# A change to a kernel

A Trainium2 kernel in raw Bass. Each change is traced through the code before it is run; then its result is given, and at the end why.

## The inputs

From the reference program:

~~~python
kernel_name = 'mk_xattn_ffn_d1_seqx_r2_39a11a'
~~~

The reference program's inputs, by name, type and shape:

~~~text
x: float32 [16, 512, 512]
ctx_1024: float32 [16, 512, 512]
L0_ffn_w_gate: float32 [2048, 512]
L0_ffn_w_up: float32 [2048, 512]
L0_ffn_w_down: float32 [512, 2048]
~~~

## The kernel

This version passes the check below.

~~~python
import concourse.bass as bass
from concourse import mybir
from contextlib import ExitStack
import numpy as np
B, S, H = 16, 512, 512
INNER = 2048
P = 128
CH = S // P
NT = B * CH
HEADS, HD = 16, 32
GR = H // P
HPG = P // HD
NC = INNER // 512
KB = INNER // P
EPS = 1e-5
QMAX = 127.0
MAGIC = 12582912.0
LAG = 6
WPARTS = 4
BODY = 8
class Tile:
    def __init__(self, i, k):
        self.i, self.k = i, k
    def __add__(self, d):
        return Tile(self.i, self.k + d)
    def __sub__(self, d):
        return Tile(self.i, self.k - d)
    def exists(self):
        return self.i is not None or 0 <= self.k < NT
    def chunk(self):
        return self.k % CH
    def of(self, per_body, here):
        return here if self.i is None else self.i * per_body + here
    def times(self, a, b):
        return self.of(BODY * a, a * self.k + b)
    def uses(self, ring, each):
        return self.of(BODY // ring * each, each * (self.k // ring))
    def states(self, b):
        return self.of((CH - 1) * BODY // CH, (CH - 1) * (self.k // CH) + b)
FIRST = 3
LOOPS = (NT - 1 - LAG - 1 - FIRST + 1) // BODY
def wait(eng, sem, value):
    if isinstance(value, int) and value <= 0:
        return
    eng.wait_ge(sem, value)
def steps(eng, one, end=NT + 1):
    for s in range(-LAG - 1, FIRST):
        one(Tile(None, s))
    with eng.Fori(0, LOOPS) as i:
        for u in range(FIRST, FIRST + BODY):
            one(Tile(i, u))
    for s in range(FIRST + BODY * LOOPS, end):
        one(Tile(None, s))
def retention_bitffn_kernel(nc, x, ctx_in, w_gate_t, w_up_t, w_down_t, tables, causal, out):
    fp32, bf16 = mybir.dt.float32, mybir.dt.bfloat16
    ALU, ACT, AX = mybir.AluOpType, mybir.ActivationFunctionType, mybir.AxisListType
    ctx = ExitStack()
    with ctx:
        def sb(name, shape, dt=fp32):
            return ctx.enter_context(nc.sbuf_tensor(name, shape, dt))
        def sem(name):
            return ctx.enter_context(nc.semaphore(name))
        tab = sb("tab", [P, 4, CH, H])
        QCOS, QSIN, KCOS, KSIN = range(4)
        causal_sb = sb("causal_sb", [P, 512])
        ident = sb("ident", [P, P])
        identb = sb("identb", [P, P], bf16)
        ones = sb("ones", [P, P])
        neghalf = sb("neghalf", [P, 1])
        eps = sb("eps", [P, 1])
        wgu = sb("wgu", [P, 2, GR, INNER], bf16)
        wg, wu = wgu[:, 0], wgu[:, 1]
        ffn = sb("ffn", [P, 4 * INNER])
        stage_up = sb("stage_up", [P, 4 * INNER])
        wd = stage_up[:, 0:2 * INNER].bitcast(bf16).rearrange("p (k n) -> p k n", k=KB)
        wsum = sb("wsum", [P, 3 * WPARTS])
        wtot = sb("wtot", [P, 3])
        wmean = sb("wmean", [P, 3])
        winv = sb("winv", [P, 3])
        wdq = sb("wdq", [P, 3])
        x_sb = sb("x_sb", [P, 4, H])
        c_sb = sb("c_sb", [P, 4, H])
        xn = sb("xn", [P, H])
        qr = sb("qr", [P, H])
        kr = sb("kr", [P, 2, H])
        qtmp = sb("qtmp", [P, H])
        ktmp = sb("ktmp", [P, H])
        qT = sb("qT", [P, 2, H])
        kT = sb("kT", [P, 2, H])
        sm = sb("sm", [P, HPG, 512])
        st = sb("st", [P, GR, P])
        oT = sb("oT", [P, H])
        x2 = sb("x2", [P, 8, H])
        xn2 = sb("xn2", [P, H])
        xq = sb("xq", [P, H], bf16)
        xqT = sb("xqT", [P, 8, GR, P], bf16)
        bn1 = sb("bn1", [P, 6])
        mv1 = sb("mv1", [P, 2, 2])
        ve1 = sb("ve1", [P, 1])
        rstd1 = sb("rstd1", [P, 2])
        bn2 = sb("bn2", [P, 6])
        mv2 = sb("mv2", [P, 2, 2])
        ve2 = sb("ve2", [P, 1])
        rstd2 = sb("rstd2", [P, 2])
        amax = sb("amax", [P, 1])
        amaxc = sb("amaxc", [P, 8])
        ainv = sb("ainv", [P, 1])
        aqs = sb("aqs", [P, 1])
        sg = sb("sg", [P, 4])
        su = sb("su", [P, 4])
        pr = ffn[:, 0:4096].rearrange("p (b n) -> p b n", b=2)
        yb = ffn[:, 4096:5120].rearrange("p (b n) -> p b n", b=2)
        gs = ffn[:, 5120:6144].rearrange("p (b n) -> p b n", b=2)
        hq = ffn[:, 6144:7168].bitcast(bf16)
        hqT = ffn[:, 7168:8192].bitcast(bf16).rearrange("p (k n) -> p k n", k=KB)
        pm = sb("pm", [P, NC])
        pmax = sb("pmax", [P, 1])
        hm = sb("hm", [P, 1])
        hinv = sb("hinv", [P, 1])
        hqs = sb("hqs", [P, 1])
        so = sb("so", [P, 4])
        bank = [ctx.enter_context(nc.psum_tensor(f"bank{n}", [P, 512], fp32)) for n in range(8)]
        GATE_BANK, UP_BANK = [0, 2, 1, 0], [1, 0, 2, 1]
        xqT_ps = bank[2][:, 0:256].bitcast(bf16)
        total_ps = bank[2][:, 256:256 + WPARTS]
        dn_ps = bank[3]
        sc_ps = bank[4:8]
        st_ps, oT_ps = bank[4], bank[5]
        hT_ps = bank[7][:, :].bitcast(bf16)
        x_loaded = [sem(f"x_loaded{n}") for n in range(4)]
        c_loaded = [sem(f"c_loaded{n}") for n in range(4)]
        ktab_loaded = [sem(f"ktab_loaded{n}") for n in range(CH)]
        qtab_loaded = [sem(f"qtab_loaded{n}") for n in range(CH)]
        causal_loaded = sem("causal_loaded")
        w_loaded = [[sem(f"w_loaded{n}_{q}") for q in range(WPARTS)] for n in range(3)]
        out_stored = [sem(f"out_stored{n}") for n in range(2)]
        consts_set = sem("consts_set")
        w_summed = sem("w_summed")
        w_total = sem("w_total")
        w_small = sem("w_small")
        w_rounded = sem("w_rounded")
        w_narrowed = sem("w_narrowed")
        w_ready = sem("w_ready")
        bn1_done, mv1_done = sem("bn1_done"), sem("mv1_done")
        ve1_done, rstd1_done = sem("ve1_done"), sem("rstd1_done")
        xn_done = sem("xn_done")
        k_products, k_rotated = sem("k_products"), sem("k_rotated")
        q_products, q_rotated = sem("q_products"), sem("q_rotated")
        q_transposed, k_transposed = sem("q_transposed"), sem("k_transposed")
        qT_copied, kT_copied = sem("qT_copied"), sem("kT_copied")
        scores_done, masked = sem("scores_done"), sem("masked")
        state_product, state_updated, state_zeroed = sem("state_product"), sem("state_updated"), sem("state_zeroed")
        attn_done, attn_copied, attn_natural = sem("attn_done"), sem("attn_copied"), sem("attn_natural")
        x2_done, bn2_done, mv2_done = sem("x2_done"), sem("bn2_done"), sem("mv2_done")
        ve2_done, rstd2_done = sem("ve2_done"), sem("rstd2_done")
        xn2_done, amax_done, amaxc_done = sem("xn2_done"), sem("amax_done"), sem("amaxc_done")
        ainv_done, aqs_done, x_rounded = sem("ainv_done"), sem("aqs_done"), sem("x_rounded")
        gu_scales = sem("gu_scales")
        xq_done, xq_transposed, xqT_copied = sem("xq_done"), sem("xq_transposed"), sem("xqT_copied")
        gate_done, up_done = sem("gate_done"), sem("up_done")
        silu_done, prod_done, pm_done = sem("silu_done"), sem("prod_done"), sem("pm_done")
        pmax_done, hm_done, hinv_done, hqs_done = sem("pmax_done"), sem("hm_done"), sem("hinv_done"), sem("hqs_done")
        h_rounded, hq_done = sem("h_rounded"), sem("hq_done")
        h_transposed, hqT_copied = sem("h_transposed"), sem("hqT_copied")
        down_done, y_done = sem("down_done"), sem("y_done")
        x_tiles = x.rearrange("b (c p) h -> (b c) p h", p=P)
        c_tiles = ctx_in.rearrange("b (c p) h -> (b c) p h", p=P)
        out_tiles = out.rearrange("b (c p) h -> (b c) p h", p=P)
        flat = "p k n -> p (k n)"
        GATE, UP, DOWN = range(3)
        weights = [(w_gate_t.rearrange("(k p) n -> p k n", p=P), ffn[:, :], wg.rearrange(flat)),
                   (w_up_t.rearrange("(k p) n -> p k n", p=P), stage_up[:, :], wu.rearrange(flat)),
                   (w_down_t.rearrange("(k p) n -> p k n", p=P), ffn[:, :], wd.rearrange(flat))]
        WCOL = 4 * INNER // WPARTS
        SUM, ROUND = range(2)
        PREPARE = [[(SUM, GATE, 0), (SUM, GATE, 1), (SUM, GATE, 2), (SUM, GATE, 3)],
                   [(SUM, UP, 0), (SUM, UP, 1), (ROUND, GATE, 0), (ROUND, GATE, 1)],
                   [(SUM, UP, 2), (SUM, UP, 3), (ROUND, GATE, 2), (ROUND, GATE, 3)],
                   [(SUM, DOWN, 0), (SUM, DOWN, 1), (ROUND, UP, 0), (ROUND, UP, 1)],
                   [(SUM, DOWN, 2), (SUM, DOWN, 3), (ROUND, UP, 2), (ROUND, UP, 3)],
                   [(ROUND, DOWN, 0), (ROUND, DOWN, 1), (ROUND, DOWN, 2), (ROUND, DOWN, 3)]]
        assert len(PREPARE) == LAG
        def early(s):
            return s.i is None and s.k < 0
        def preparation(s, q):
            return PREPARE[s.k + LAG][q] if early(s) and s.k >= -LAG else (None, None, None)
        def scaling(s):
            return (s.k + LAG) // 2 if early(s) and (s.k + LAG) % 2 == 1 and s.k >= -LAG else None
        def narrowing(s):
            last = [part for part in PREPARE[s.k + LAG - 1] if part[0] == ROUND] if early(s) and s.k > -LAG else []
            return last + ([part for part in PREPARE[-1] if part[0] == ROUND] if s.i is None and s.k == -1 else [])
        def attn_bank(n):
            return bank[0] if early(n - LAG + 1) else bank[6]
        def qk_banks(n):
            return (bank[1], bank[3]) if n.i is None and n.k <= LAG else (bank[4], bank[5])
        block = ctx.enter_context(nc.Block())
        @block.sync
        def _(sp):
            def load_x(n):
                wait(sp, x2_done, n.times(1, -3))
                sp.dma_start(x_sb[:, n.k % 4, :], x_tiles[n.times(1, 0)]).then_inc(x_loaded[n.k % 4], 16)
            def load_ctx(n):
                wait(sp, attn_done, n.times(1, -3))
                sp.dma_start(c_sb[:, n.k % 4, :], c_tiles[n.times(1, 0)]).then_inc(c_loaded[n.k % 4], 16)
            def load_tables(c, first, loaded):
                sp.dma_start(tab[:, first:first + 2, c, :],
                             tables[first:first + 2, P * c:P * (c + 1), :].rearrange("t p h -> p t h"))\
                  .then_inc(loaded[c], 16)
            def load_weight(m, parts):
                src, stage, _ = weights[m]
                k, n = src.shape[1:]
                for q in parts:
                    if m == DOWN:
                        sp.wait_ge(w_narrowed, GATE * WPARTS + q + 1)
                    sp.dma_start(stage[:, q * WCOL:(q + 1) * WCOL].rearrange("p (k n) -> p k n", n=n),
                                 src[:, q * k // WPARTS:(q + 1) * k // WPARTS, :]).then_inc(w_loaded[m][q], 16)
            def step(s):
                n, t = s + LAG + 1, s - 2
                if n.exists():
                    load_ctx(n)
                    if s.i is None and n.k < CH:
                        load_tables(n.k, KCOS, ktab_loaded)
                    load_x(n)
                    if s.i is None and n.k < CH:
                        load_tables(n.k, QCOS, qtab_loaded)
                if s.i is None and n.k == 0:
                    sp.dma_start(causal_sb[:, :], causal).then_inc(causal_loaded, 16)
                if s.i is None and n.k == 1:
                    load_weight(GATE, range(WPARTS))
                if s.i is None and n.k == 2:
                    load_weight(UP, range(WPARTS))
                if s.i is None and n.k == 5:
                    load_weight(DOWN, (0, 1))
                if s.i is None and n.k == 6:
                    load_weight(DOWN, (2, 3))
                if t.exists():
                    wait(sp, y_done, t.times(1, 1))
                    sp.dma_start(out_tiles[t.times(1, 0)], yb[:, t.k % 2, :]).then_inc(out_stored[t.k % 2], 16)
            steps(sp, step, NT + 2)
            for slot in range(2):
                sp.wait_ge(out_stored[slot], 16 * NT // 2)
        @block.gpsimd
        def _(pool):
            g = nc.gpsimd
            g.memset(ident[:, :], 0.0).then_inc(consts_set, 1)
            g.memset(ones[:, :], 1.0).then_inc(consts_set, 1)
            g.memset(neghalf[:, :], -0.5).then_inc(consts_set, 1)
            g.memset(eps[:, :], EPS).then_inc(consts_set, 1)
            g.memset(st[:, :, :], 0.0).then_inc(consts_set, 1)
            pool.wait_ge(consts_set, 5)
            g.affine_select(out=ident[:, :], in_=ident[:, :], compare_op=ALU.not_equal, fill=1.0, base=0,
                            pattern=[[-1, P]], channel_multiplier=1).then_inc(consts_set, 1)
            pool.wait_ge(consts_set, 6)
            g.tensor_copy(identb[:, :], ident[:, :]).then_inc(consts_set, 1)
            def rstd(n, mv_done, mv, ve, ve_done, r, r_done):
                slot = n.k % 2
                wait(pool, mv_done, n.times(1, 1))
                g.tensor_tensor(ve[:, :], mv[:, slot, 1:2], eps[:, :], ALU.add).then_inc(ve_done, 1)
                wait(pool, ve_done, n.times(1, 1))
                g.tensor_tensor(r[:, slot:slot + 1], ve[:, :], neghalf[:, :], ALU.pow).then_inc(r_done, 1)
            def rotate(n, src, dst, tmp, cos, sin, products, rotated):
                pairs = lambda a: a.rearrange("p (i two) -> p i two", two=2)
                c = n.chunk()
                g.tensor_tensor(dst, src, tab[:, cos, c, :], ALU.mult).then_inc(products, 1)
                g.tensor_tensor(pairs(tmp), pairs(src)[:, :, ::-1], pairs(tab[:, sin, c, :]),
                                ALU.mult).then_inc(products, 1)
                wait(pool, products, n.times(2, 2))
                g.tensor_tensor(dst, dst, tmp, ALU.add).then_inc(rotated, 1)
            def rotate_k(n):
                slot = n.k % 4
                wait(pool, c_loaded[slot], n.uses(4, 16) + 16)
                wait(pool, attn_done, n.times(1, -1))
                if n.i is None and n.k < CH:
                    pool.wait_ge(ktab_loaded[n.k], 16)
                rotate(n, c_sb[:, slot, :], kr[:, n.k % 2, :], ktmp[:, :], KCOS, KSIN, k_products, k_rotated)
            def rotate_q(n):
                wait(pool, xn_done, n.times(1, 1))
                wait(pool, q_transposed, n.times(1, 0))
                if n.i is None and n.k < CH:
                    pool.wait_ge(qtab_loaded[n.k], 16)
                rotate(n, xn[:, :], qr[:, :], qtmp[:, :], QCOS, QSIN, q_products, q_rotated)
            def step(s):
                n = s + LAG
                if (n + 1).exists():
                    rotate_k(n + 1)
                if (n - 1).exists():
                    rstd(n - 1, mv2_done, mv2, ve2, ve2_done, rstd2, rstd2_done)
                if (n + 1).exists():
                    rotate_q(n + 1)
                if (n + 2).exists():
                    rstd(n + 2, mv1_done, mv1, ve1, ve1_done, rstd1, rstd1_done)
            rstd(Tile(None, 0), mv1_done, mv1, ve1, ve1_done, rstd1, rstd1_done)
            steps(pool, step)
        @block.scalar
        def _(act):
            a = nc.scalar
            def copy_qk(n):
                q_ps, k_ps = qk_banks(n)
                wait(act, q_transposed, n.times(1, 1))
                wait(act, attn_done, n.times(1, -1))
                a.activation(qT[:, n.k % 2, :], q_ps[:, :], ACT.Copy).then_inc(qT_copied, 1)
                wait(act, k_transposed, n.times(1, 1))
                a.activation(kT[:, n.k % 2, :], k_ps[:, :], ACT.Copy).then_inc(kT_copied, 1)
            def copy_attn(n):
                wait(act, attn_done, n.times(1, 1))
                wait(act, attn_natural, n.times(1, 0))
                a.activation(oT[:, :], oT_ps[:, :], ACT.Copy).then_inc(attn_copied, 1)
            def convert_x(n):
                wait(act, x_rounded, n.times(1, 1))
                wait(act, xq_transposed, n.times(1, 0))
                a.activation(xq[:, :], xn2[:, :], ACT.Copy, bias=-MAGIC).then_inc(xq_done, 1)
            def copy_xqT(n):
                wait(act, xq_transposed, n.times(1, 1))
                wait(act, up_done, n.times(4, -28))
                a.activation(xqT[:, n.k % 8, :, :].rearrange("p k n -> p (k n)"), xqT_ps,
                             ACT.Copy).then_inc(xqT_copied, 1)
            def silu(t, c):
                wait(act, gate_done, t.times(4, c + 1))
                if c == 0:
                    wait(act, gu_scales, t.times(2, 2))
                wait(act, prod_done, t.times(4, c - 1))
                a.activation(gs[:, c % 2, :], bank[GATE_BANK[c]][:, :], ACT.Silu,
                             scale=sg[:, t.k % 4:t.k % 4 + 1]).then_inc(silu_done, 1)
            def convert_h(t, half):
                wait(act, h_rounded, t.times(2, half + 1))
                wait(act, h_transposed, t.times(2, half - 1))
                a.activation(hq[:, 1024 * half:1024 * (half + 1)],
                             pr[:, t.k % 2, 1024 * half:1024 * (half + 1)], ACT.Copy,
                             bias=-MAGIC).then_inc(hq_done, 1)
            def copy_hT(t, half):
                wait(act, h_transposed, t.times(2, half + 1))
                wait(act, down_done, t.times(1, 0))
                a.activation(hqT[:, 8 * half:8 * (half + 1), :].rearrange("p k n -> p (k n)"), hT_ps,
                             ACT.Copy).then_inc(hqT_copied, 1)
            def prepare_weight(s, q):
                what, m, q = preparation(s, q)
                if m is None:
                    return
                _, stage, dst = weights[m]
                cols = slice(q * WCOL, (q + 1) * WCOL)
                if what == SUM:
                    act.wait_ge(w_loaded[m][q], 16)
                    wait(act, w_summed, m * WPARTS + q)
                    a.activation(x2[:, 6:8, :].rearrange("p b n -> p (b n)").bitcast(bf16), stage[:, cols], ACT.Abs,
                                 accum_out=wsum[:, m * WPARTS + q:m * WPARTS + q + 1]).then_inc(w_summed, 1)
                else:
                    act.wait_ge(w_small, 4 * m + 4)
                    a.activation(stage[:, cols], stage[:, cols], ACT.Copy, scale=winv[:, m:m + 1],
                                 bias=MAGIC).then_inc(w_rounded, 1)
            def early_step(s):
                n = s + LAG
                prepare_weight(s, 0)
                prepare_weight(s, 1)
                if (n - 1).exists():
                    convert_x(n - 1)
                    copy_xqT(n - 1)
                copy_qk(n + 1)
                prepare_weight(s, 2)
                if n.exists():
                    copy_attn(n)
                prepare_weight(s, 3)
            def step(s):
                if early(s):
                    return early_step(s)
                n = s + LAG
                if s.exists():
                    silu(s, 0)
                if n.exists() and not early(s - 1):
                    copy_qk(n)
                if (s - 1).exists():
                    copy_hT(s - 1, 0)
                if s.exists():
                    silu(s, 1)
                if (s - 1).exists():
                    copy_hT(s - 1, 1)
                if s.exists():
                    silu(s, 2)
                if (n - 1).exists():
                    convert_x(n - 1)
                if s.exists():
                    silu(s, 3)
                if (n - 1).exists():
                    copy_xqT(n - 1)
                if s.exists():
                    convert_h(s, 0)
                if n.exists():
                    copy_attn(n)
                if s.exists():
                    convert_h(s, 1)
            steps(act, step)
        @block.vector
        def _(dve):
            v = nc.vector
            def ln1_stats(n):
                slot = n.k % 4
                wait(dve, x_loaded[slot], n.uses(4, 16) + 16)
                v.bn_stats(bn1[:, :], x_sb[:, slot, :]).then_inc(bn1_done, 1)
            def ln1_wait(n):
                wait(dve, bn1_done, n.times(1, 1))
            def ln1_aggregate(n):
                v.bn_aggr(mv1[:, n.k % 2, :], bn1[:, :]).then_inc(mv1_done, 1)
            def ln1_apply(n):
                m = n.k % 2
                wait(dve, rstd1_done, n.times(1, 1))
                wait(dve, q_rotated, n.times(1, 0))
                v.tensor_scalar(xn[:, :], x_sb[:, n.k % 4, :], mv1[:, m, 0:1], rstd1[:, m:m + 1],
                                ALU.subtract, ALU.mult).then_inc(xn_done, 1)
            def mask_scores(n):
                if n.i is None and n.k == 0:
                    dve.wait_ge(causal_loaded, 16)
                wait(dve, scores_done, n.times(1, 1))
                wait(dve, attn_done, n.times(1, 0))
                for j in range(HPG):
                    v.tensor_tensor(sm[:, j, :], sc_ps[j][:, :], causal_sb[:, :], ALU.mult).then_inc(masked, 1)
            def update_state(n):
                c = n.chunk()
                if c == CH - 1:
                    return
                wait(dve, state_product, n.states(c + 1))
                wait(dve, attn_done, n.times(1, 1))
                for j in range(HPG):
                    r = slice(HD * j, HD * (j + 1))
                    new = st_ps[r, :].rearrange("p (g n) -> p g n", g=GR)[:, :, r]
                    if c == 0:
                        ins = v.tensor_copy(st[r, :, r], new)
                    else:
                        ins = v.tensor_tensor(st[r, :, r], new, st[r, :, r], ALU.add)
                ins.then_inc(state_updated, 1)
            def residual_stats(n):
                slot = n.k % 8
                wait(dve, attn_natural, n.times(1, 1))
                v.tensor_tensor(x2[:, slot, :], attn_bank(n)[:, :], x_sb[:, n.k % 4, :], ALU.add).then_inc(x2_done, 1)
                wait(dve, x2_done, n.times(1, 1))
                v.bn_stats(bn2[:, :], x2[:, slot, :]).then_inc(bn2_done, 1)
            def ln2_wait(n):
                wait(dve, bn2_done, n.times(1, 1))
            def ln2_aggregate(n):
                v.bn_aggr(mv2[:, n.k % 2, :], bn2[:, :]).then_inc(mv2_done, 1)
            def quantise_x(n):
                m, slot = n.k % 2, n.k % 8
                wait(dve, rstd2_done, n.times(1, 1))
                wait(dve, xq_done, n.times(1, 0))
                v.tensor_scalar(xn2[:, :], x2[:, slot, :], mv2[:, m, 0:1], rstd2[:, m:m + 1],
                                ALU.subtract, ALU.mult).then_inc(xn2_done, 1)
                wait(dve, xn2_done, n.times(1, 1))
                v.tensor_reduce(amax[:, :], xn2[:, :], AX.X, ALU.max, apply_absolute_value=True).then_inc(amax_done, 1)
                wait(dve, amax_done, n.times(1, 1))
                v.tensor_scalar(amaxc[:, slot:slot + 1], amax[:, :], 1e-5, None, ALU.max).then_inc(amaxc_done, 1)
                wait(dve, amaxc_done, n.times(1, 1))
                v.reciprocal(ainv[:, :], amaxc[:, slot:slot + 1]).then_inc(ainv_done, 1)
                wait(dve, ainv_done, n.times(1, 1))
                v.tensor_scalar(aqs[:, :], ainv[:, :], QMAX, None, ALU.mult).then_inc(aqs_done, 1)
                wait(dve, aqs_done, n.times(1, 1))
                v.tensor_scalar(xn2[:, :], xn2[:, :], aqs[:, :], MAGIC, ALU.mult, ALU.add).then_inc(x_rounded, 1)
            def scales(n):
                slot, of = n.k % 4, n.k % 8
                v.tensor_scalar(sg[:, slot:slot + 1], amaxc[:, of:of + 1], wdq[:, GATE:GATE + 1], None,
                                ALU.mult).then_inc(gu_scales, 1)
                v.tensor_scalar(su[:, slot:slot + 1], amaxc[:, of:of + 1], wdq[:, UP:UP + 1], None,
                                ALU.mult).then_inc(gu_scales, 1)
            def product(t, c):
                wait(dve, up_done, t.times(4, c + 1))
                wait(dve, silu_done, t.times(4, c + 1))
                if c == 0:
                    wait(dve, hq_done, t.times(2, -2))
                cols = pr[:, t.k % 2, 512 * c:512 * (c + 1)]
                v.tensor_tensor(cols, bank[UP_BANK[c]][:, :], gs[:, c % 2, :], ALU.mult).then_inc(prod_done, 1)
                wait(dve, prod_done, t.times(4, c + 1))
                v.tensor_reduce(pm[:, c:c + 1], cols, AX.X, ALU.max, apply_absolute_value=True).then_inc(pm_done, 1)
            def quantise_h(t):
                slot = t.k % 4
                wait(dve, pm_done, t.times(4, 4))
                v.tensor_reduce(pmax[:, :], pm[:, :], AX.X, ALU.max).then_inc(pmax_done, 1)
                wait(dve, gu_scales, t.times(2, 2))
                wait(dve, pmax_done, t.times(1, 1))
                v.tensor_scalar(hm[:, :], pmax[:, :], su[:, slot:slot + 1], 1e-5, ALU.mult, ALU.max).then_inc(hm_done, 1)
                wait(dve, hm_done, t.times(1, 1))
                v.reciprocal(hinv[:, :], hm[:, :]).then_inc(hinv_done, 1)
                v.tensor_scalar(so[:, slot:slot + 1], hm[:, :], wdq[:, DOWN:DOWN + 1], None, ALU.mult)
                wait(dve, hinv_done, t.times(1, 1))
                v.tensor_scalar(hqs[:, :], hinv[:, :], su[:, slot:slot + 1], QMAX, ALU.mult, ALU.mult).then_inc(hqs_done, 1)
                wait(dve, hqs_done, t.times(1, 1))
                for half in range(2):
                    cols = pr[:, t.k % 2, 1024 * half:1024 * (half + 1)]
                    v.tensor_scalar(cols, cols, hqs[:, :], MAGIC, ALU.mult, ALU.add).then_inc(h_rounded, 1)
            def finish(t):
                wait(dve, down_done, t.times(1, 1))
                wait(dve, out_stored[t.k % 2], t.uses(2, 16))
                v.scalar_tensor_tensor(out=yb[:, t.k % 2, :], in0=dn_ps[:, :], scalar=so[:, t.k % 4:t.k % 4 + 1],
                                       in1=x2[:, t.k % 8, :], op0=ALU.mult, op1=ALU.add).then_inc(y_done, 1)
            def scale_weight(s):
                m = scaling(s)
                if m is None:
                    return
                one, before = slice(m, m + 1), 4 * m
                dve.wait_ge(w_total, m + 1)
                v.reduce_sum(wtot[:, one], total_ps, AX.X).then_inc(w_small, 1)
                dve.wait_ge(w_small, before + 1)
                v.tensor_scalar(wmean[:, one], wtot[:, one], 1.0 / (H * INNER), 1e-5, ALU.mult, ALU.max).then_inc(w_small, 1)
                dve.wait_ge(w_small, before + 2)
                v.tensor_scalar(wdq[:, one], wmean[:, one], 1.0 / QMAX, None, ALU.mult).then_inc(w_small, 1)
                v.reciprocal(winv[:, one], wmean[:, one]).then_inc(w_small, 1)
            def narrow_weight(m, q):
                _, stage, dst = weights[m]
                cols, part = slice(q * WCOL, (q + 1) * WCOL), m * WPARTS + q + 1
                dve.wait_ge(w_rounded, part)
                v.tensor_scalar(dst[:, cols], stage[:, cols], MAGIC, 1.0, ALU.subtract, ALU.min).then_inc(w_narrowed, 1)
                dve.wait_ge(w_narrowed, part)
                v.tensor_scalar(dst[:, cols], dst[:, cols], -1.0, None, ALU.max).then_inc(w_ready, 1)
            def step(s):
                n = s + LAG
                if (n + 1).exists():
                    ln1_apply(n + 1)
                if s.exists():
                    product(s, 0)
                if (n - 1).exists():
                    residual_stats(n - 1)
                    ln2_wait(n - 1)
                if s.exists():
                    product(s, 1)
                if (n - 1).exists():
                    ln2_aggregate(n - 1)
                scale_weight(s)
                if (n + 2).exists():
                    ln1_stats(n + 2)
                    ln1_wait(n + 2)
                if (n - 1).exists():
                    quantise_x(n - 1)
                if (n + 2).exists():
                    ln1_aggregate(n + 2)
                if (s + 1).exists():
                    scales(s + 1)
                if s.exists():
                    product(s, 2)
                if n.exists():
                    mask_scores(n)
                for _, m, q in narrowing(s):
                    narrow_weight(m, q)
                if s.exists():
                    product(s, 3)
                    quantise_h(s)
                if (s - 1).exists():
                    finish(s - 1)
                if n.exists():
                    update_state(n)
            dve.wait_ge(consts_set, 7)
            ln1_stats(Tile(None, 0))
            ln1_wait(Tile(None, 0))
            ln1_aggregate(Tile(None, 0))
            steps(dve, step)
        @block.tensor
        def _(pe):
            mm = nc.tensor.matmul
            def transpose_qk(n):
                q_ps, k_ps = qk_banks(n)
                wait(pe, q_rotated, n.times(1, 1))
                if q_ps is bank[4]:
                    wait(pe, masked, n.times(4, 0))
                    wait(pe, state_updated, (n - 1).states(min((n - 1).chunk(), 2) + 1))
                else:
                    wait(pe, qT_copied, n.times(1, 0))
                for g in range(GR):
                    last = nc.tensor.transpose(q_ps[:, P * g:P * (g + 1)], qr[:, P * g:P * (g + 1)], ident[:, :])
                last.then_inc(q_transposed, 1)
                wait(pe, k_rotated, n.times(1, 1))
                if k_ps is bank[5]:
                    wait(pe, attn_copied, n.times(1, 0))
                else:
                    wait(pe, kT_copied, n.times(1, 0))
                for g in range(GR):
                    last = nc.tensor.transpose(k_ps[:, P * g:P * (g + 1)], kr[:, n.k % 2, P * g:P * (g + 1)],
                                               ident[:, :])
                last.then_inc(k_transposed, 1)
            def transpose_attn(n):
                wait(pe, attn_copied, n.times(1, 1))
                if attn_bank(n) is bank[6]:
                    wait(pe, masked, n.times(4, 4))
                else:
                    wait(pe, x2_done, n.times(1, 0))
                for g in range(GR):
                    last = nc.tensor.transpose(attn_bank(n)[:, P * g:P * (g + 1)], oT[:, P * g:P * (g + 1)], ident[:, :])
                last.then_inc(attn_natural, 1)
            def transpose_h(t, half, n):
                wait(pe, hq_done, t.times(2, half + 1))
                if half == 0:
                    wait(pe, masked, min(4 * NT, n.times(4, 0)) if n.i is None else n.times(4, 0))
                else:
                    wait(pe, hqT_copied, t.times(2, 1))
                for k in range(8):
                    last = nc.tensor.transpose(hT_ps[:, P * k:P * (k + 1)],
                                               hq[:, 1024 * half + P * k:1024 * half + P * (k + 1)], identb[:, :])
                last.then_inc(h_transposed, 1)
            def scores(n, t, half):
                if half == 0:
                    wait(pe, qT_copied, n.times(1, 1))
                    wait(pe, kT_copied, n.times(1, 1))
                    if qk_banks(n)[0] is not bank[4]:
                        wait(pe, state_updated, (n - 1).states(min((n - 1).chunk(), 2) + 1))
                        wait(pe, attn_copied, n.times(1, 0))
                    if not early(n - LAG):
                        wait(pe, x2_done, n.times(1, 0))
                    wait(pe, hqT_copied, t.times(2, 0))
                for g in range(2 * half, 2 * half + 2):
                    cols = slice(P * g, P * (g + 1))
                    for j in range(HPG):
                        r = slice(HD * j, HD * (j + 1))
                        last = mm(sc_ps[j][:, cols], kT[r, n.k % 2, cols], qT[r, n.k % 2, cols], start=True, stop=True)
                if half == 1:
                    last.then_inc(scores_done, 1)
            def attend(n):
                slot, c = n.k % 4, n.chunk()
                wait(pe, c_loaded[slot], n.uses(4, 16) + 16)
                wait(pe, masked, n.times(4, 1))
                if c < CH - 1:
                    for g in range(GR):
                        cols = slice(P * g, P * (g + 1))
                        last = mm(st_ps[:, cols], kr[:, n.k % 2, cols], c_sb[:, slot, cols], start=True, stop=True)
                    last.then_inc(state_product, 1)
                wait(pe, masked, n.times(4, 4))
                for g in range(GR):
                    for j in range(HPG):
                        last = mm(oT_ps[HD * j:HD * (j + 1), P * g:P * (g + 1)],
                                  c_sb[:, slot, P * g + HD * j:P * g + HD * (j + 1)],
                                  sm[:, j, P * g:P * (g + 1)], start=(g == 0), stop=(c == 0), skip_group_check=True)
                if c > 0:
                    wait(pe, state_updated, n.states(c))
                    for g in range(GR):
                        cols = slice(P * g, P * (g + 1))
                        last = mm(oT_ps[:, cols], st[:, g, :], qT[:, n.k % 2, cols], start=False, stop=True,
                                  skip_group_check=True)
                last.then_inc(attn_done, 1)
            def transpose_xq(n, t):
                wait(pe, xq_done, n.times(1, 1))
                wait(pe, prod_done, min(4 * NT, t.times(4, 3)) if t.i is None else t.times(4, 3))
                for g in range(GR):
                    last = nc.tensor.transpose(xqT_ps[:, P * g:P * (g + 1)], xq[:, P * g:P * (g + 1)], identb[:, :])
                last.then_inc(xq_transposed, 1)
            def gate(t, c):
                cols = slice(512 * c, 512 * (c + 1))
                if c == 0:
                    wait(pe, xqT_copied, t.times(1, 1))
                if c == 0:
                    wait(pe, silu_done, t.times(4, 0))
                elif c >= 2:
                    wait(pe, prod_done, t.times(4, c - 1))
                for k in range(GR):
                    last = mm(bank[GATE_BANK[c]][:, :], xqT[:, t.k % 8, k, :], wg[:, k, cols], start=(k == 0), stop=(k == GR - 1))
                last.then_inc(gate_done, 1)
            def up(t, c):
                cols = slice(512 * c, 512 * (c + 1))
                if c == 0:
                    wait(pe, prod_done, t.times(4, 0))
                else:
                    wait(pe, silu_done, t.times(4, c))
                for k in range(GR):
                    last = mm(bank[UP_BANK[c]][:, :], xqT[:, t.k % 8, k, :], wu[:, k, cols], start=(k == 0), stop=(k == GR - 1))
                last.then_inc(up_done, 1)
            def down(t):
                wait(pe, hqT_copied, t.times(2, 2))
                wait(pe, y_done, t.times(1, 0))
                for k in range(KB):
                    last = mm(dn_ps[:, :], hqT[:, k, :], wd[:, k, :], start=(k == 0), stop=(k == KB - 1))
                last.then_inc(down_done, 1)
            def total_weight(s):
                m = scaling(s)
                if m is None:
                    return
                wait(pe, xqT_copied, s.k + LAG - 1)
                pe.wait_ge(w_summed, WPARTS * (m + 1))
                mm(total_ps, ones[:, :], wsum[:, m * WPARTS:(m + 1) * WPARTS],
                   start=True, stop=True).then_inc(w_total, 1)
            def early_step(s):
                n = s + LAG
                if (n - 1).exists():
                    transpose_attn(n - 1)
                if n.exists():
                    scores(n, s, 0)
                    scores(n, s, 1)
                total_weight(s)
                if (n - 1).exists():
                    if scaling(s) is not None:
                        pe.wait_ge(w_small, 4 * scaling(s) + 1)
                    transpose_xq(n - 1, s)
                transpose_qk(n + 1)
                if n.exists():
                    attend(n)
            def step(s):
                if early(s):
                    return early_step(s)
                n = s + LAG
                if s.i is None and s.k == 0:
                    pe.wait_ge(w_ready, 3 * WPARTS)
                    pe.wait_ge(qT_copied, LAG + 1)
                    pe.wait_ge(kT_copied, LAG + 1)
                if s.exists():
                    gate(s, 0)
                    up(s, 0)
                if n.exists() and not early(s - 1):
                    transpose_qk(n)
                if (n - 1).exists():
                    transpose_attn(n - 1)
                if (s - 1).exists():
                    transpose_h(s - 1, 0, n)
                if s.exists():
                    gate(s, 1)
                    up(s, 1)
                if (s - 1).exists():
                    transpose_h(s - 1, 1, n)
                if s.exists():
                    gate(s, 2)
                    up(s, 2)
                if n.exists():
                    scores(n, s, 0)
                if s.exists():
                    gate(s, 3)
                if n.exists():
                    scores(n, s, 1)
                if s.exists():
                    up(s, 3)
                if (n - 1).exists():
                    transpose_xq(n - 1, s)
                if (s - 1).exists():
                    down(s - 1)
                if n.exists():
                    attend(n)
            pe.wait_ge(consts_set, 7)
            steps(pe, step)
def xpos_tables():
    f = np.float32
    half = HD // 2
    lin = np.linspace(f(np.log(1.0 / 32.0)), f(np.log(1.0 / 512.0)), HEADS, dtype=f)
    gam = (f(1.0) - np.exp(lin)).astype(np.float64)
    base = ((np.arange(0, HD, 2, dtype=f) + f(0.4 * HD)) / f(1.4 * HD)).astype(np.float64)
    inv_freq = f(1.0) / np.power(f(10000.0), np.arange(half, dtype=f) / f(half))
    pos = np.arange(S, dtype=f)
    angle = (pos[:, None] * inv_freq[None, :]).astype(f).astype(np.float64)
    p64 = np.arange(S, dtype=np.float64)
    scale = base[None, :] ** (p64 / 512.0)[:, None]
    decay = gam[None, :] ** p64[:, None]
    sign = np.array([-1.0, 1.0])
    res = []
    for down in (False, True):
        amp = decay[:, :, None] * scale[:, None, :]
        if down:
            amp = 1.0 / amp
        c = np.repeat((np.cos(angle)[:, None, :] * amp)[..., None], 2, axis=-1)
        s = (np.sin(angle)[:, None, :] * amp)[..., None] * sign
        res += [c.reshape(S, H), s.reshape(S, H)]
    return np.stack(res).astype(f)
_OUT = ((B, S, H), 'float32')
def kernel(x, ctx_1024, L0_ffn_w_gate, L0_ffn_w_up, L0_ffn_w_down):
    import numpy as _np
    import concourse.bacc as _bacc
    from concourse import mybir as _mybir
    from concourse.bass_utils import run_bass_kernel_spmd as _run
    key, query = _np.arange(P)[:, None], _np.arange(P)[None, :]
    given = {
        "x": _np.ascontiguousarray(x),
        "ctx": _np.ascontiguousarray(ctx_1024),
        "w_gate_t": _np.ascontiguousarray(_np.asarray(L0_ffn_w_gate).T),
        "w_up_t": _np.ascontiguousarray(_np.asarray(L0_ffn_w_up).T),
        "w_down_t": _np.ascontiguousarray(_np.asarray(L0_ffn_w_down).T),
        "tables": xpos_tables(),
        "causal": _np.tile((key <= query).astype(_np.float32), (1, GR)),
    }
    nc = _bacc.Bacc("TRN2", target_bir_lowering=False, num_devices=1)
    arrays, args = {}, []
    for name, a in given.items():
        arrays[f"in_{name}"] = a
        args.append(nc.dram_tensor(f"in_{name}", a.shape, _mybir.dt.from_np(a.dtype), kind="ExternalInput").ap())
    shape, dtype = _OUT
    args.append(nc.dram_tensor("out_0", shape, _mybir.dt.from_np(_np.dtype(dtype)), kind="ExternalOutput").ap())
    retention_bitffn_kernel(nc, *args)
    r = _run(nc, [arrays], core_ids=[0])
    return r.results[0]["out_0"]
~~~

## The check

Each version is built for the chip and then run in the instruction-level simulator with its race detector on. The run must end, and the outputs must be finite and agree with the reference within bounds. A version can fail by a data race, a semaphore race, a deadlock, NaN or inf, wrong values, a read of memory that it has not written, or a refusal by the build. The simulator fills memory that was never written with NaN and refuses most reads of bytes that still belong to an earlier tile.

## Change 1, to the kernel above

~~~diff
--- before.py
+++ after.py
@@ -64,7 +64,6 @@
         QCOS, QSIN, KCOS, KSIN = range(4)
         causal_sb = sb("causal_sb", [P, 512])
         ident = sb("ident", [P, P])
-        identb = sb("identb", [P, P], bf16)
         ones = sb("ones", [P, P])
         neghalf = sb("neghalf", [P, 1])
         eps = sb("eps", [P, 1])
@@ -121,12 +120,10 @@
         so = sb("so", [P, 4])
         bank = [ctx.enter_context(nc.psum_tensor(f"bank{n}", [P, 512], fp32)) for n in range(8)]
         GATE_BANK, UP_BANK = [0, 2, 1, 0], [1, 0, 2, 1]
-        xqT_ps = bank[2][:, 0:256].bitcast(bf16)
-        total_ps = bank[2][:, 256:256 + WPARTS]
+        total_ps = bank[2][:, 0:WPARTS]
         dn_ps = bank[3]
         sc_ps = bank[4:8]
         st_ps, oT_ps = bank[4], bank[5]
-        hT_ps = bank[7][:, :].bitcast(bf16)
         x_loaded = [sem(f"x_loaded{n}") for n in range(4)]
         c_loaded = [sem(f"c_loaded{n}") for n in range(4)]
         ktab_loaded = [sem(f"ktab_loaded{n}") for n in range(CH)]
@@ -156,12 +153,12 @@
         xn2_done, amax_done, amaxc_done = sem("xn2_done"), sem("amax_done"), sem("amaxc_done")
         ainv_done, aqs_done, x_rounded = sem("ainv_done"), sem("aqs_done"), sem("x_rounded")
         gu_scales = sem("gu_scales")
-        xq_done, xq_transposed, xqT_copied = sem("xq_done"), sem("xq_transposed"), sem("xqT_copied")
+        xq_done, xq_transposed = sem("xq_done"), sem("xq_transposed")
         gate_done, up_done = sem("gate_done"), sem("up_done")
         silu_done, prod_done, pm_done = sem("silu_done"), sem("prod_done"), sem("pm_done")
         pmax_done, hm_done, hinv_done, hqs_done = sem("pmax_done"), sem("hm_done"), sem("hinv_done"), sem("hqs_done")
         h_rounded, hq_done = sem("h_rounded"), sem("hq_done")
-        h_transposed, hqT_copied = sem("h_transposed"), sem("hqT_copied")
+        h_transposed = [sem(f"h_transposed{n}") for n in range(2)]
         down_done, y_done = sem("down_done"), sem("y_done")
         x_tiles = x.rearrange("b (c p) h -> (b c) p h", p=P)
         c_tiles = ctx_in.rearrange("b (c p) h -> (b c) p h", p=P)
@@ -214,6 +211,15 @@
                         sp.wait_ge(w_narrowed, GATE * WPARTS + q + 1)
                     sp.dma_start(stage[:, q * WCOL:(q + 1) * WCOL].rearrange("p (k n) -> p k n", n=n),
                                  src[:, q * k // WPARTS:(q + 1) * k // WPARTS, :]).then_inc(w_loaded[m][q], 16)
+            def transpose_h(t, half):
+                wait(sp, hq_done, t.times(2, half + 1))
+                wait(sp, down_done, t.times(1, 0))
+                sp.dma_start_transpose(hqT[:, 8 * half:8 * (half + 1), :],
+                                       hq[:, 1024 * half:1024 * (half + 1)]).then_inc(h_transposed[half], 16)
+            def transpose_xq(n):
+                wait(sp, xq_done, n.times(1, 1))
+                wait(sp, up_done, n.times(4, -28))
+                sp.dma_start_transpose(xqT[:, n.k % 8, :, :], xq[:, :]).then_inc(xq_transposed, 16)
             def step(s):
                 n, t = s + LAG + 1, s - 2
                 if n.exists():
@@ -236,6 +242,11 @@
                 if t.exists():
                     wait(sp, y_done, t.times(1, 1))
                     sp.dma_start(out_tiles[t.times(1, 0)], yb[:, t.k % 2, :]).then_inc(out_stored[t.k % 2], 16)
+                if (s - 1).exists():
+                    transpose_h(s - 1, 0)
+                    transpose_h(s - 1, 1)
+                if (s + LAG - 1).exists():
+                    transpose_xq(s + LAG - 1)
             steps(sp, step, NT + 2)
             for slot in range(2):
                 sp.wait_ge(out_stored[slot], 16 * NT // 2)
@@ -250,8 +261,6 @@
             pool.wait_ge(consts_set, 5)
             g.affine_select(out=ident[:, :], in_=ident[:, :], compare_op=ALU.not_equal, fill=1.0, base=0,
                             pattern=[[-1, P]], channel_multiplier=1).then_inc(consts_set, 1)
-            pool.wait_ge(consts_set, 6)
-            g.tensor_copy(identb[:, :], ident[:, :]).then_inc(consts_set, 1)
             def rstd(n, mv_done, mv, ve, ve_done, r, r_done):
                 slot = n.k % 2
                 wait(pool, mv_done, n.times(1, 1))
@@ -307,13 +316,8 @@
                 a.activation(oT[:, :], oT_ps[:, :], ACT.Copy).then_inc(attn_copied, 1)
             def convert_x(n):
                 wait(act, x_rounded, n.times(1, 1))
-                wait(act, xq_transposed, n.times(1, 0))
+                wait(act, xq_transposed, n.times(16, 0))
                 a.activation(xq[:, :], xn2[:, :], ACT.Copy, bias=-MAGIC).then_inc(xq_done, 1)
-            def copy_xqT(n):
-                wait(act, xq_transposed, n.times(1, 1))
-                wait(act, up_done, n.times(4, -28))
-                a.activation(xqT[:, n.k % 8, :, :].rearrange("p k n -> p (k n)"), xqT_ps,
-                             ACT.Copy).then_inc(xqT_copied, 1)
             def silu(t, c):
                 wait(act, gate_done, t.times(4, c + 1))
                 if c == 0:
@@ -323,15 +327,10 @@
                              scale=sg[:, t.k % 4:t.k % 4 + 1]).then_inc(silu_done, 1)
             def convert_h(t, half):
                 wait(act, h_rounded, t.times(2, half + 1))
-                wait(act, h_transposed, t.times(2, half - 1))
+                wait(act, h_transposed[half], t.times(16, 0))
                 a.activation(hq[:, 1024 * half:1024 * (half + 1)],
                              pr[:, t.k % 2, 1024 * half:1024 * (half + 1)], ACT.Copy,
                              bias=-MAGIC).then_inc(hq_done, 1)
-            def copy_hT(t, half):
-                wait(act, h_transposed, t.times(2, half + 1))
-                wait(act, down_done, t.times(1, 0))
-                a.activation(hqT[:, 8 * half:8 * (half + 1), :].rearrange("p k n -> p (k n)"), hT_ps,
-                             ACT.Copy).then_inc(hqT_copied, 1)
             def prepare_weight(s, q):
                 what, m, q = preparation(s, q)
                 if m is None:
@@ -353,7 +352,6 @@
                 prepare_weight(s, 1)
                 if (n - 1).exists():
                     convert_x(n - 1)
-                    copy_xqT(n - 1)
                 copy_qk(n + 1)
                 prepare_weight(s, 2)
                 if n.exists():
@@ -367,20 +365,13 @@
                     silu(s, 0)
                 if n.exists() and not early(s - 1):
                     copy_qk(n)
-                if (s - 1).exists():
-                    copy_hT(s - 1, 0)
                 if s.exists():
                     silu(s, 1)
-                if (s - 1).exists():
-                    copy_hT(s - 1, 1)
-                if s.exists():
                     silu(s, 2)
                 if (n - 1).exists():
                     convert_x(n - 1)
                 if s.exists():
                     silu(s, 3)
-                if (n - 1).exists():
-                    copy_xqT(n - 1)
                 if s.exists():
                     convert_h(s, 0)
                 if n.exists():
@@ -543,7 +534,7 @@
                     finish(s - 1)
                 if n.exists():
                     update_state(n)
-            dve.wait_ge(consts_set, 7)
+            dve.wait_ge(consts_set, 6)
             ln1_stats(Tile(None, 0))
             ln1_wait(Tile(None, 0))
             ln1_aggregate(Tile(None, 0))
@@ -580,17 +571,7 @@
                 for g in range(GR):
                     last = nc.tensor.transpose(attn_bank(n)[:, P * g:P * (g + 1)], oT[:, P * g:P * (g + 1)], ident[:, :])
                 last.then_inc(attn_natural, 1)
-            def transpose_h(t, half, n):
-                wait(pe, hq_done, t.times(2, half + 1))
-                if half == 0:
-                    wait(pe, masked, min(4 * NT, n.times(4, 0)) if n.i is None else n.times(4, 0))
-                else:
-                    wait(pe, hqT_copied, t.times(2, 1))
-                for k in range(8):
-                    last = nc.tensor.transpose(hT_ps[:, P * k:P * (k + 1)],
-                                               hq[:, 1024 * half + P * k:1024 * half + P * (k + 1)], identb[:, :])
-                last.then_inc(h_transposed, 1)
-            def scores(n, t, half):
+            def scores(n, half):
                 if half == 0:
                     wait(pe, qT_copied, n.times(1, 1))
                     wait(pe, kT_copied, n.times(1, 1))
@@ -599,7 +580,6 @@
                         wait(pe, attn_copied, n.times(1, 0))
                     if not early(n - LAG):
                         wait(pe, x2_done, n.times(1, 0))
-                    wait(pe, hqT_copied, t.times(2, 0))
                 for g in range(2 * half, 2 * half + 2):
                     cols = slice(P * g, P * (g + 1))
                     for j in range(HPG):
@@ -629,16 +609,10 @@
                         last = mm(oT_ps[:, cols], st[:, g, :], qT[:, n.k % 2, cols], start=False, stop=True,
                                   skip_group_check=True)
                 last.then_inc(attn_done, 1)
-            def transpose_xq(n, t):
-                wait(pe, xq_done, n.times(1, 1))
-                wait(pe, prod_done, min(4 * NT, t.times(4, 3)) if t.i is None else t.times(4, 3))
-                for g in range(GR):
-                    last = nc.tensor.transpose(xqT_ps[:, P * g:P * (g + 1)], xq[:, P * g:P * (g + 1)], identb[:, :])
-                last.then_inc(xq_transposed, 1)
             def gate(t, c):
                 cols = slice(512 * c, 512 * (c + 1))
                 if c == 0:
-                    wait(pe, xqT_copied, t.times(1, 1))
+                    wait(pe, xq_transposed, t.times(16, 16))
                 if c == 0:
                     wait(pe, silu_done, t.times(4, 0))
                 elif c >= 2:
@@ -656,7 +630,8 @@
                     last = mm(bank[UP_BANK[c]][:, :], xqT[:, t.k % 8, k, :], wu[:, k, cols], start=(k == 0), stop=(k == GR - 1))
                 last.then_inc(up_done, 1)
             def down(t):
-                wait(pe, hqT_copied, t.times(2, 2))
+                wait(pe, h_transposed[0], t.times(16, 16))
+                wait(pe, h_transposed[1], t.times(16, 16))
                 wait(pe, y_done, t.times(1, 0))
                 for k in range(KB):
                     last = mm(dn_ps[:, :], hqT[:, k, :], wd[:, k, :], start=(k == 0), stop=(k == KB - 1))
@@ -665,7 +640,7 @@
                 m = scaling(s)
                 if m is None:
                     return
-                wait(pe, xqT_copied, s.k + LAG - 1)
+                wait(pe, w_small, 4 * m)
                 pe.wait_ge(w_summed, WPARTS * (m + 1))
                 mm(total_ps, ones[:, :], wsum[:, m * WPARTS:(m + 1) * WPARTS],
                    start=True, stop=True).then_inc(w_total, 1)
@@ -674,13 +649,9 @@
                 if (n - 1).exists():
                     transpose_attn(n - 1)
                 if n.exists():
-                    scores(n, s, 0)
-                    scores(n, s, 1)
+                    scores(n, 0)
+                    scores(n, 1)
                 total_weight(s)
-                if (n - 1).exists():
-                    if scaling(s) is not None:
-                        pe.wait_ge(w_small, 4 * scaling(s) + 1)
-                    transpose_xq(n - 1, s)
                 transpose_qk(n + 1)
                 if n.exists():
                     attend(n)
@@ -690,6 +661,7 @@
                 n = s + LAG
                 if s.i is None and s.k == 0:
                     pe.wait_ge(w_ready, 3 * WPARTS)
+                    pe.wait_ge(w_small, 4 * 3)
                     pe.wait_ge(qT_copied, LAG + 1)
                     pe.wait_ge(kT_copied, LAG + 1)
                 if s.exists():
@@ -699,31 +671,24 @@
                     transpose_qk(n)
                 if (n - 1).exists():
                     transpose_attn(n - 1)
-                if (s - 1).exists():
-                    transpose_h(s - 1, 0, n)
                 if s.exists():
                     gate(s, 1)
                     up(s, 1)
-                if (s - 1).exists():
-                    transpose_h(s - 1, 1, n)
-                if s.exists():
                     gate(s, 2)
                     up(s, 2)
                 if n.exists():
-                    scores(n, s, 0)
+                    scores(n, 0)
                 if s.exists():
                     gate(s, 3)
                 if n.exists():
-                    scores(n, s, 1)
+                    scores(n, 1)
                 if s.exists():
                     up(s, 3)
-                if (n - 1).exists():
-                    transpose_xq(n - 1, s)
                 if (s - 1).exists():
                     down(s - 1)
                 if n.exists():
                     attend(n)
-            pe.wait_ge(consts_set, 7)
+            pe.wait_ge(consts_set, 6)
             steps(pe, step)
 def xpos_tables():
     f = np.float32
~~~

### Trace

1. The hunks, in order.
 - `identb` is removed; `total_ps` moves to columns 0–3 of bank 2; `xqT_ps` (bank 2) and `hT_ps` (bank 7) are removed.
 - `xqT_copied` and `hqT_copied` are removed; `h_transposed` becomes two semaphores, and `xq_transposed` now counts in 16s.
 - SP gains `transpose_h` and `transpose_xq`, as DMA transposes at the end of each step.
 - Pool drops the seventh constant.
 - ACT drops `copy_xqT` and `copy_hT`; `convert_x` and `convert_h` wait on DMA counts.
 - DVE and PE wait for `consts_set` 6.
 - PE drops its bf16 transposes; `gate` and `down` wait for the DMAs; `total_weight` waits on `w_small`, and PE step 0 waits for `w_small` 12.

2. Constants. Pool's remaining increments are five memsets plus one `affine_select`, 6 in all, which matches both waits. The two surviving uses of an identity, `transpose_qk` and `transpose_attn`, take fp32 `ident`. No printed line still names `identb`. Closed.

3. Operands of the DMA transposes. `xq` is [128,512] bf16 and goes to `xqT[:, n.k % 8, :, :]`, [128,4,128]. A half of `hq` is [128,1024] bf16 and goes to [128,8,128]. The Trainium skill's DMA page asks for HWDGE, an SBUF destination, a 2-byte dtype, partitions in multiples of 16 and 32-byte alignment; the issuer is SP, and the column offsets 1024·half and 128·k are multiples of 32 bytes. The block layout wanted is out[p,k,n] = in[n,128k+p]; the printed lines do not show how the builder treats a 3-D destination, so a small doubt remains there. All the transposes come from SP, one stream, so the cross-stream corruption does not arise.

4. Can two DMAs on one semaphore blur a count? `convert_x(n)` waits `xq_transposed` ≥ 16n before rewriting `xq`, and `transpose_xq(n)` waits `xq_done` ≥ n+1. For n=0 the waits are 0 and 1; for n=1 they are 16 and 2. One transpose at a time is in flight on it. `convert_h(t, half)` waits `h_transposed[half]` ≥ 16t, so each half has its own serial chain. Closed by those waits.

5. Reuse of the destinations. `xqT` slot n%8: `up_done` ≥ 4n−28 = 4(n−7) means tiles through n−8 are finished, the last user of the slot. `hqT`: `down_done` ≥ t covers `down(t-1)`. The readers `gate` (16t+16) and `down` (16t+16 on both halves) wait for the full count. No open access here.

6. PSUM after the removals. `total_ps` in bank 2 is rewritten for m only after `w_small` ≥ 4m; the first increment for a weight is the `reduce_sum` that reads it, so the read is past. Gate tiles in bank 2 come after PE's wait for `w_small` 12. Bank 7 now has only scores, and `attend(n)` waits `masked` 4n+4 before the next scores overwrite it. Both banks are ordered.

7. SP is now a queue that stalls on ACT's progress. Before, its early steps held loads and waits on `x2_done`, `attn_done` and `w_narrowed` only. Question: does any load queued behind a new transpose wait feed the ACT instruction that the transpose waits for? The loads sit at n = s+7: GATE at n=1 (s=−6), UP at n=2 (s=−5), DOWN parts 0,1 at n=5 (s=−2), DOWN parts 2,3 at n=6 (s=−1). `transpose_xq(s + LAG - 1)` is tile s+5, at the end of step s, so tile 0 at s=−5, tile 1 at s=−4, tile 2 at s=−3, tile 3 at s=−2.

8. ACT's `early_step` by hand. It calls `prepare_weight(s, 0)` and `prepare_weight(s, 1)`, then `convert_x(n - 1)` with n = s+6, which is tile s+5.
 - s=−6: SUM GATE 0–3, loaded by SP at s=−6. No `convert_x`.
 - s=−5: SUM UP 0 and 1; the UP load was issued in SP step −5, ahead of that step's transpose. Then `convert_x(0)`, and `xq_done`=1 releases SP's tile 0.
 - s=−4: SUM UP 2 and 3, already issued; `convert_x(1)`, `xq_done`=2, SP's tile 1 goes out.
 - s=−3: `PREPARE[3]` begins `(SUM, DOWN, 0), (SUM, DOWN, 1)`. `act.wait_ge(w_loaded[m][q], 16)` waits for DOWN part 0. `convert_x(2)` stands behind it.

9. SP at s=−3: n=4, so no weight load; after `load_ctx(4)` and `load_x(4)` it reaches `transpose_xq(2)` with `wait(sp, xq_done, n.times(1, 1))`, that is `xq_done` ≥ 3. The third increment is `convert_x(2)` on ACT. The load of DOWN part 0 is in SP step −2, after this wait. So SP waits for ACT's third conversion, and ACT waits for a load that SP has not issued.

10. Could another line break the cycle? `xq_done` is incremented only in `convert_x`, once per tile. `w_loaded[DOWN][0]` is incremented only by `load_weight(DOWN, (0, 1))` under `n.k == 5`. Each engine executes its own program with blocking waits, and the early steps are unrolled, with no alternate path. In the old order SP had no `xq_done` wait, so step −2 was reached freely. The cycle stands on every schedule.

11. Forecast. Counts, slot reuse, PSUM ordering and operand rules held up; the 3-D destination of the transpose leaves a small chance of a build refusal. The certain fault is the cycle between SP's step −3 wait for `xq_done` ≥ 3 and ACT's wait for the DOWN weight load of SP's step −2. It is met before any output tile is stored, so a hang is expected.

Verdict before the run: it deadlocks (chance of passing: 3 in 100).

### Result

The version deadlocked.

~~~text
DeadlockException: Deadlock detected!
simulate(): machine quiescent with 44 timeline(s) still parked — deadlock:
  core 0 I-1163: parked on SemWait { wait: SyncWait { sync_type: semaphore, id: 169, ant_name: Some("x_rounded"), wait_mode: sem_ge_imm, wait_value: Some(1), wait_reg: None }, receive_overhead_ns: 8 }
  core 0 I-2116: parked on SemWait { wait: SyncWait { sync_type: semaphore, id: 103, ant_name: Some("x_loaded3"), wait_mode: sem_ge_imm, wait_value: Some(16), wait_reg: None }, receive_overhead_ns: 7 }
  core 0 I-4213: parked on SemWait { wait: SyncWait { sync_type: semaphore, id: 152, ant_name: Some("masked"), wait_mode: sem_ge_imm, wait_value: Some(5), wait_reg: None }, receive_overhead_ns: 29 }
[cut]
~~~

## Trying a fix

DVE at step −5 calls `ln1_stats(3)` before `quantise_x(0)`, and parks on `x_loaded3` ≥ 16. ACT's `convert_x(0)` parks on `x_rounded` ≥ 1, and PE's `attend(1)` on `masked` ≥ 5, whose `mask_scores(1)` also follows on DVE. `load_x(3)` is in SP step −4, behind the new `transpose_xq(0)` of step −5, which likely waits for `xq_done` ≥ 1. That closes a cycle two steps before trace steps 9 and 10 expected one. The added call for tile s+5 set both off. One repair is to issue `load_x(s + 8)` first, and the DOWN parts before tiles 2 and 3. Taking tile s+4 after the loads does both; moving only the weight load leaves the first cycle.

~~~diff
--- before.py
+++ after.py
@@ -246,6 +246,6 @@
                     transpose_h(s - 1, 0)
                     transpose_h(s - 1, 1)
-                if (s + LAG - 1).exists():
-                    transpose_xq(s + LAG - 1)
+                if (s + LAG - 2).exists():
+                    transpose_xq(s + LAG - 2)
             steps(sp, step, NT + 2)
             for slot in range(2):
~~~

Every transpose wait in SP step s now rests on ACT, DVE or PE work of step s−1 or earlier, while `convert_x(s + 5)` needs only the transpose of tile s+4. DOWN parts 0 and 1 precede tile 2, parts 2 and 3 precede tile 3. Counts and slots stay the same, and tile 63 is issued at s=59. The remaining risk is a fault the hang hid, chiefly the block layout the DMA transpose gives its 3-D destination. Chance of passing: 75 in 100.

The patched version passed the check.

The pass confirms that moving `transpose_xq` one SP step later cures the deadlock in the simulator; it was not run on a chip. It gives up one step of lead, and the transpose also queues behind `hq_done`, an order its data does not need. "`convert_x(s + 5)` needs only the transpose of tile s+4" is false: it also waits on `x_rounded`. The first try's "likely" for SP's wait guessed at a left-out line; the code bears it out.

## Why change 1 failed

The rule comes from the code: a wait in one engine's program blocks all that follows it there, so a load must not stand behind a wait that needs that load. Before the change the transposes and their waits were in PE's program, which issues no loads, and SP reached each load without waiting on `xq_done` or `hq_done`. A chip would hang too, since no increment can arrive.

The trace in hindsight. The outcome was right, but the cycle named was not the one met. Step 7 asked the deciding question and tested only weight loads, not `load_x`.

Step 8 is false: "`xq_done`=1 releases SP's tile 0"; `xq_done` stays 0. Its "`xq_done`=2, SP's tile 1 goes out" fails likewise.

Step 9's "it reaches `transpose_xq(2)`" is false: SP stops at tile 0, s=−5. Step 11's "SP's step −3 wait for `xq_done` ≥ 3" should be step −5, ≥ 1, and the missing load is `load_x(3)`. The DOWN cycle is in the code but lies behind the first, so no run met it; the patched version's order removes it as well.

Step 3's doubt about a 3-D destination is settled for build and simulator by the patched version's identical operands.

To carry over. When a wait on computed data is added to a queue that also issues loads, list every later load on that queue and check, tile by tile from the first, which engine needs it before it can meet the wait, activation loads as well as weights.
